# A change to a kernel

A Trainium2 kernel in Tile. Each change is traced through the code before it is run; then its result is given, and at the end why.

## The inputs

The reference program's inputs, by name, type and shape:

~~~text
x: float32 [4, 1024, 256]
ctx_1024: float32 [4, 77, 256]
_lenS2: int32 [4]
L0_attn_ln_w: float32 [256]
L0_attn_ln_b: float32 [256]
L0_attn_Wq: float32 [256, 256]
L0_attn_Wk: float32 [256, 256]
L0_attn_Wv: float32 [256, 512]
L0_attn_conv_q: float32 [256, 4]
L0_attn_conv_k: float32 [256, 4]
L0_attn_conv_v: float32 [512, 4]
L0_attn_Wb: float32 [256, 4]
L0_attn_Wa: float32 [256, 4]
L0_attn_A_log: float32 [4]
L0_attn_dt_bias: float32 [4]
L0_attn_Wg: float32 [256, 512]
L0_attn_norm_w: float32 [128]
L0_attn_Wo: float32 [512, 256]
L0_xattn_Wq: float32 [256, 1024]
L0_xattn_Wk: float32 [256, 1024]
L0_xattn_Wv: float32 [256, 1024]
L0_xattn_Wo: float32 [1024, 256]
L0_xattn_q_norm_w: float32 [64]
L0_xattn_k_norm_w: float32 [64]
L0_ffn_router_w: float32 [8, 256]
L0_ffn_gate_w: float32 [8, 256, 512]
L0_ffn_gate_b: float32 [8, 512]
L0_ffn_up_w: float32 [8, 256, 512]
L0_ffn_up_b: float32 [8, 512]
L0_ffn_down_w: float32 [8, 512, 256]
L0_ffn_down_b: float32 [8, 256]
~~~

## The kernel

This version passes the check below. Parts that the changes do not touch are left out, as marked.

~~~python
from contextlib import ExitStack, contextmanager
from itertools import chain, islice
import numpy as np
import concourse.bass as bass
import concourse.tile as tile
from concourse import mybir
from concourse._compat import with_exitstack
F32 = mybir.dt.float32
I32 = mybir.dt.int32
AF = mybir.ActivationFunctionType
ALU = mybir.AluOpType
AX = mybir.AxisListType
PSUM = bass.MemoryType.PSUM
P = 128
B, T, D = 4, 1024, 256
NS = T // P
KC = D // P
H, HK, HV = 4, 64, 128
DV = H * HV
NCH = (2 * D + DV) // P
NQK = 2 * D // P
KCONV = 4
HALO = KCONV - 1
XH, XD, SC = 16, 64, 77
XC = XH * XD // P
HH = XH // 2
HS = HH * SC
NV = (HS + P - 1) // P
NE, FF = 8, 512
FC = FF // P
EPS = 1e-5
Q = 32
NQ = P // Q
NT = (2 * B * T + NE * (P - 1)) // P
STRIDE = B * T + P
NROW = NE * STRIDE + NE * P
NF = 24
assert NF * P <= 2 * B * (NS - 2) * P - NE * (P - 1)
DX = D + 4
EW = 2 * KC * FF
EV = FC * D
B_G, B_U, B_D = 0, NE * FF, 2 * NE * FF
C_LNW, C_LNB = 0, KC
C_CONV = 2 * KC
C_XQ = C_CONV + NCH * KCONV
C_XK = C_XQ + 1
C_GB = C_XK + 1
C_UB = C_GB + NE * FC
NCOLS = C_UB + NE * FC
R_ALOG, R_DT, R_NW = 0, H, 2 * H
NROWS = 2 * H + HV
K_ID, K_LE, K_GT, K_NGE, K_ONE = range(5)
NSQ = 5
N_POS, N_PART, N_HEAD = 0, SC, SC + 1
N_ROWS = N_HEAD + 2
N_LT = N_ROWS + 2 * H * 4
N_NUM = N_LT + NE * NE
N_FREE = N_NUM + NE
N_STEP = N_FREE + NE
N_UNIT = N_STEP + max(NT, B * T // P)
NNARROW = N_UNIT + Q * Q // 2
def _consts():
    k = np.arange(P)[:, None]
    c = np.arange(P)[None, :]
    sq = np.zeros((NSQ, P, P), np.float32)
    sq[K_ID] = k == c
    sq[K_LE] = k <= c
    sq[K_GT] = k > c
    sq[K_NGE] = -1.0 * (c >= k)
    sq[K_ONE] = 1.0
    narrow = np.zeros((P, NNARROW), np.float32)
    narrow[:, N_POS : N_POS + SC] = np.arange(SC)
    narrow[:, N_PART] = np.arange(P)
    narrow[:, N_HEAD : N_HEAD + 2] = k // XD == np.arange(2)
    for r in range(2):
        for n in range(2):
            c0 = N_ROWS + (2 * r + n) * 2 * H + n * H + 2 * r
            narrow[:, c0 : c0 + 2] = k // XD == np.arange(2)
    e = np.arange(NE)
    narrow[:, N_LT : N_LT + NE * NE] = (e[None, :] < e[:, None]).reshape(-1)
    narrow[:, N_NUM : N_NUM + NE] = e
    narrow[:, N_FREE : N_FREE + NE] = e * STRIDE - 1
    narrow[:, N_STEP:N_UNIT] = np.arange(N_UNIT - N_STEP) * P
    unit = np.eye(Q, dtype=np.float32).reshape(Q // 2, 2, Q)
    narrow[: P // 2, N_UNIT:] = unit[:, 0].reshape(-1)
    narrow[P // 2 :, N_UNIT:] = unit[:, 1].reshape(-1)
    return np.ascontiguousarray(sq.transpose(1, 0, 2)), narrow
@with_exitstack
def kernel_body(ctx: ExitStack, tc: tile.TileContext, a: dict, out: bass.AP):
    nc = tc.nc
    mm = nc.tensor.matmul
    def bc(ap, shape):
        return ap.to_broadcast(shape)
    const = ctx.enter_context(tc.tile_pool(name="const", bufs=1))
    banks = ExitStack()
    ps_pool = [banks.enter_context(tc.tile_pool(name="ps", bufs=8, space=PSUM))]
    def bank(name, tag="bank", bufs=None):
        kw = {} if bufs is None else {"bufs": bufs}
        return ps_pool[0].tile([P, 512], F32, tag=tag, name=name, **kw)
    def new_banks(name, bufs, **kw):
        banks.close()
        ps_pool[0] = banks.enter_context(tc.tile_pool(name=name, bufs=bufs, space=PSUM, **kw))
    sq = const.tile([P, NSQ, P], F32, name="sq")
    nc.sync.dma_start(out=sq, in_=a["consts"])
    nw = const.tile([P, N_UNIT], F32, name="nw")
    nc.sync.dma_start(out=nw, in_=a["narrow"][:, 0:N_UNIT])
    cols = const.tile([P, NCOLS], F32, name="cols")
    nc.sync.dma_start(out=cols, in_=a["cols"])
    rows = const.tile([P, NROWS], F32, name="rows")
    nc.sync.dma_start(out=rows, in_=a["rows"])
    ident, le, gt, nge, ones = (sq[:, n, :] for n in (K_ID, K_LE, K_GT, K_NGE, K_ONE))
    rw = const.tile([P, KC, NE], F32, name="rw")
    nc.scalar.dma_start(out=rw, in_=a["rwT"].rearrange("(c p) e -> p c e", p=P))
    nhalf = const.tile([P, XH], F32, name="nhalf")
    nc.gpsimd.memset(nhalf, -0.5)
    phalf = const.tile([P, B], F32, name="phalf")
    nc.gpsimd.memset(phalf, 0.5)
    xg = tc.dram_tile([NROW, DX], F32, name="xg")
    bd = tc.dram_tile([2 * NE * FC, P], F32, name="bd")
    pbr = bank("pbr")
    nc.tensor.transpose(pbr[0 : 2 * NE * FC, 0:P], cols[:, C_GB:NCOLS], ident)
    br = const.tile([2 * NE * FC, P], F32, name="br")
    nc.vector.tensor_copy(br, pbr[0 : 2 * NE * FC, 0:P])
    nc.sync.dma_start(out=bd, in_=br)
    zero = const.tile([P, 1, DX], F32, name="zero")
    nc.gpsimd.memset(zero, 0.0)
    nc.vector.tensor_scalar_add(zero[:, 0, D : D + 1], nw[:, N_PART : N_PART + 1], float(NS * B * P))
    nc.scalar.dma_start(
        out=xg[NE * STRIDE :, :].rearrange("(r p) d -> p r d", p=P), in_=bc(zero, [P, NE, DX])
    )
    ab = tc.dram_tile([2 * NQ * B * H, Q * Q], F32, name="ab")
    ub = tc.dram_tile([2 * NQ * B * H, Q * Q], F32, name="ub")
    xd = tc.dram_tile([NS * B * P + P, D], F32, name="xd")
    nc.scalar.dma_start(out=xd[NS * B * P :, :], in_=zero[:, 0, 0:D])
    def tokens(i, src=None):
        if src is None:
            return xd[i * B * P : (i + 1) * B * P, :].rearrange("(b p) d -> p b d", b=B)
        return src[:, i * P : (i + 1) * P, :].rearrange("b p d -> p b d")
    def rsqrt(pool, src, n, eps, scale, name):
        r = pool.tile([P, n], F32, tag=name, name=name, bufs=4)
        nc.vector.tensor_scalar(r, src, scale, eps, ALU.mult, ALU.add)
        nc.gpsimd.tensor_tensor(r, r, nhalf[:, :n], ALU.pow)
        return r
    def layernorm(pool, dst, src, name):
        st = pool.tile([P, 6], F32, tag=f"st{name}", name=f"st{name}", bufs=4)
        mv = pool.tile([P, 2], F32, tag=f"mv{name}", name=f"mv{name}", bufs=4)
        nc.vector.bn_stats(st, src)
        nc.vector.bn_aggr(mv, st)
        r = rsqrt(pool, mv[:, 1:2], 1, EPS, 1.0, f"rs{name}")
        nc.vector.tensor_scalar(dst, src, mv[:, 0:1], r, ALU.subtract, ALU.mult)
    def scales(pool, mv, n, name):
        r, nm = (pool.tile([P, n], F32, tag=f"{t}{name}", name=t, bufs=4) for t in ("rs", "nm"))
        nc.vector.tensor_scalar_add(r, mv[:, :, 1], EPS)
        nc.gpsimd.tensor_tensor(r, r, nhalf[:, :n], ALU.pow)
        nc.vector.scalar_tensor_tensor(nm, mv[:, :, 0], -1.0, r, ALU.mult, ALU.mult)
        return r, nm
    alone = set()
    @contextmanager
    def in_order(*engines):
        traced = nc.cur_bb.bb.instructions
        last = traced[-1]
        yield
        first = next(k for k in reversed(range(len(traced))) if traced[k] is last) + 1
        info = mybir.DependencyInfo(mybir.DependencyClass.NoSync, mybir.DependencyReason.DATA)
        behind, fixed = {}, {}
        for ins in list(traced[first:]):
            e = ins.engine
            if e in engines:
                free = ins.name in alone
                for other in {d.get(e) for d in ((fixed,) if free else (behind, fixed))} - {None}:
                    tc.add_manual_dep(ins, other, info, reason="in order")
                behind[e] = ins.name
                if not free:
                    fixed[e] = ins.name
    def interleave(*gens):
        gens = list(gens)
        while gens:
            for g in list(gens):
                if next(g, gens) is gens:
                    gens.remove(g)
    scan_scope, proj_scope = ExitStack(), ExitStack()
    wp = scan_scope.enter_context(tc.tile_pool(name="dw", bufs=1))
    wk = scan_scope.enter_context(tc.tile_pool(name="dwk", bufs=2))
    slab = scan_scope.enter_context(tc.tile_pool(name="dslab", bufs=3))
    pj = proj_scope.enter_context(tc.tile_pool(name="pj", bufs=1, side="right"))
    wqkv = pj.tile([P, KC, NCH * P], F32, name="wqkv")
    wba = pj.tile([P, KC, 2 * H], F32, name="wba")
    off = 0
    for name, n in (("L0_attn_Wq", D), ("L0_attn_Wk", D), ("L0_attn_Wv", DV)):
        nc.scalar.dma_start(
            out=wqkv[:, :, off : off + n], in_=a[name].rearrange("(c p) n -> p c n", p=P)
        )
        off += n
    nc.scalar.dma_start(out=wba, in_=a["wba"].rearrange("(c p) n -> p c n", p=P))
    wg = wp.tile([P, KC, DV], F32, name="wg")
    nc.scalar.dma_start(out=wg, in_=a["L0_attn_Wg"].rearrange("(c p) n -> p c n", p=P))
    wo = wp.tile([P, H, D], F32, name="wo")
    nc.scalar.dma_start(out=wo, in_=a["L0_attn_Wo"].rearrange("(h p) n -> p h n", p=P))
    pnw = bank("pnw")
    nc.tensor.transpose(pnw[:, 0:P], rows[:, R_NW : R_NW + HV], ident)
    nwc = wp.tile([P, 1], F32, name="nwc")
    nc.vector.tensor_scalar_mul(nwc, pnw[:, 0:1], HV**0.5)
    nc.vector.tensor_scalar_mul(
        wo.rearrange("p h n -> p (h n)"), wo.rearrange("p h n -> p (h n)"), nwc
    )
    nega = pj.tile([P, H], F32, name="nega")
    nc.scalar.activation(nega, rows[:, R_ALOG : R_ALOG + H], AF.Exp)
    nc.vector.tensor_scalar(nega, nega, 1e30, -1.0, ALU.min, ALU.mult)
    state = []
    for b in range(B):
        s = wp.tile([P, 2, HV], F32, tag=f"state{b}", name=f"state{b}")
        nc.gpsimd.memset(s, 0.0)
        state.append(s)
    padded = []
    for j in range(4):
        z = wp.tile([P, H, P], F32, tag=f"pad{j}", name=f"pad{j}")
        nc.vector.memset(z, 0.0)
        padded.append(z)
    before = []
    def convolve(dst, c, nT):
        w0 = C_CONV + c * KCONV
        for j in range(2):
            pp = bank("pp")
            for kc in range(KC):
                mm(
                    pp[:, 0 : 2 * (HALO + P)],
                    lhsT=wqkv[:, kc, c * P : (c + 1) * P],
                    rhs=nT[:, kc, 2 * j : 2 * j + 2, :].rearrange("p b t -> p (b t)"),
                    start=kc == 0,
                    stop=kc == KC - 1,
                )
            yield
            pre = pp[:, 0 : 2 * (HALO + P)].rearrange("p (b t) -> p b t", b=2)
            ch = dst[:, 2 * j : 2 * j + 2, :]
            nc.scalar.activation(ch, pre[:, :, 0:P], AF.Identity, scale=cols[:, w0 : w0 + 1])
            for n in range(1, KCONV):
                nc.vector.scalar_tensor_tensor(
                    ch, pre[:, :, n : n + P], cols[:, w0 + n : w0 + n + 1], ch, ALU.mult, ALU.add
                )
        nc.scalar.activation(dst, dst, AF.Silu)
    def project(i, made):
        made["x"] = xi = slab.tile([P, B, D], F32, tag="xi", name="xi", bufs=3)
        nc.sync.dma_start(out=xi, in_=tokens(i, a["x"]))
        nT = slab.tile([P, KC, B, HALO + P], F32, tag="nT", name="nT")
        if i:
            nc.gpsimd.tensor_copy(nT[:, :, :, 0:HALO], before[-1][:, :, :, P:])
        else:
            nc.gpsimd.memset(nT[:, :, :, 0:HALO], 0.0)
        before.append(nT)
        mv = slab.tile([P, B, 2], F32, tag="mva", name="mva")
        for b in range(B):
            st = slab.tile([P, 6], F32, tag="sta", name="sta", bufs=4)
# ... lines 253 to 256 left out
        for b in range(B):
            n = pj.tile([P, D], F32, tag="nrm", name="nrm", bufs=4)
            nc.scalar.activation(
                n, xi[:, b, :], AF.Identity, scale=rs[:, b : b + 1], bias=nm[:, b : b + 1]
            )
            nrm.append(n)
        for c in range(KC):
            pt = bank("pt")
            for b in range(B):
                nc.tensor.transpose(
                    pt[:, b * P : (b + 1) * P], nrm[b][:, c * P : (c + 1) * P], ident
                )
            yield
            nc.scalar.activation(
                nT[:, c, :, HALO:],
                pt.rearrange("p (b t) -> p b t", b=B),
                AF.Identity,
                scale=cols[:, C_LNW + c : C_LNW + c + 1],
                bias=cols[:, C_LNB + c : C_LNB + c + 1],
            )
        pb = bank("pb")
        pba = pb[:, 0 : B * 2 * H].rearrange("p (b n) -> p b n", b=B)
        for b in range(B):
            for kc in range(KC):
                mm(
                    pba[:, b, :],
                    lhsT=nT[:, kc, b, HALO:],
                    rhs=wba[:, kc, :],
                    start=kc == 0,
                    stop=kc == KC - 1,
                )
        yield
        def small(name):
            return slab.tile([P, B, H], F32, tag=name, name=name)
        beta, za, u, s, s2, p, g = (small(n) for n in ("beta", "za", "u", "s", "s2", "p", "g"))
        nc.scalar.activation(beta, pba[:, :, 0:H], AF.Exp, scale=-1.0)
        nc.vector.tensor_tensor(
            za,
            pba[:, :, H : 2 * H],
            bc(rows[:, R_DT : R_DT + H].unsqueeze(1), [P, B, H]),
            ALU.add,
        )
        nc.vector.tensor_scalar_add(beta, beta, 1.0)
        nc.vector.reciprocal(beta, beta)
        nc.vector.scalar_tensor_tensor(u, za, -1.0, za, ALU.mult, ALU.max)
        nc.scalar.activation(u, u, AF.Exp, scale=-1.0)
        nc.vector.tensor_scalar_add(s, u, 2.0)
        nc.vector.reciprocal(s, s)
        nc.vector.tensor_tensor(s, s, u, ALU.mult)
        nc.vector.tensor_tensor(s2, s, s, ALU.mult)
        nc.vector.tensor_scalar_mul(p, s2, 1.0 / 17)
        for k in (15, 13, 11, 9, 7, 5, 3):
            nc.vector.scalar_tensor_tensor(p, p, 1.0 / k, s2, ALU.add, ALU.mult)
        nc.vector.scalar_tensor_tensor(p, p, 1.0, s, ALU.add, ALU.mult)
        nc.vector.tensor_scalar_max(za, za, 0.0)
        nc.vector.scalar_tensor_tensor(g, p, 2.0, za, ALU.mult, ALU.add)
        nc.vector.tensor_tensor(g, g, bc(nega.unsqueeze(1), [P, B, H]), ALU.mult)
        nc.vector.tensor_scalar_max(g, g, -1e30)
        kq = [slab.tile([P, 2, B, P], F32, tag=f"kq{r}", name="kq", bufs=3) for r in range(2)]
        pss = bank("pss")
        for r in range(2):
            for n in range(2):
                yield from convolve(kq[r][:, n], (1 - n) * 2 + r, nT)
                sqr = wk.tile([P, B, P], F32, tag="sqr", name="sqr", bufs=3)
                nc.scalar.activation(sqr, kq[r][:, n], AF.Square)
                yield
                o = N_ROWS + (2 * r + n) * 2 * H
                mm(
                    pss[0 : 2 * H, :],
                    lhsT=nw[:, o : o + 2 * H],
                    rhs=sqr.rearrange("p b t -> p (b t)"),
                    start=r == 0 and n == 0,
                    stop=r == 1 and n == 1,
                )
        yield
        ssT = wk.tile([P, B, P], F32, tag="sqr", name="ssT", bufs=3)
        nc.scalar.copy(ssT[0 : 2 * H].rearrange("p b t -> p (b t)"), pss[0 : 2 * H, :])
        pss = bank("psst")
        for b in range(B):
            nc.tensor.transpose(
                pss[:, b * 2 * H : (b + 1) * 2 * H], ssT[0 : 2 * H, b, :], ident[0 : 2 * H, 0 : 2 * H]
            )
        yield
        pd = bank("pd")
        for n, m in enumerate((le, gt, ones)):
            mm(
                pd[:, n * B * H : (n + 1) * B * H],
                lhsT=m,
                rhs=g.rearrange("p b h -> p (b h)"),
                start=True,
                stop=True,
            )
        yield
        ex = slab.tile([P, 3, B, H], F32, tag="ex", name="ex")
        nc.scalar.activation(ex.rearrange("p n b h -> p (n b h)"), pd[:, 0 : 3 * B * H], AF.Exp)
        el = slab.tile([P, B, 2], F32, tag="el", name="el")
        whole = ex[:, 2].rearrange("p b (r q) -> p b r q", q=2)
        for par in range(2):
            h0 = par * HK
            nc.vector.tensor_copy(el[h0 : h0 + HK], whole[h0 : h0 + HK, :, :, par])
        qw = slab.tile([P, B, 2, H], F32, tag="qw", name="qw")
        nc.vector.tensor_copy(qw[:, :, 0, :], ex[:, 0])
        nc.vector.tensor_scalar_mul(qw[:, :, 1, :], ex[:, 0], -1.0)
        eq, rk, ik, nb, cd = (small(n) for n in ("eq", "rk", "ik", "nb", "cd"))
        both = pss[:, 0 : 2 * B * H].rearrange("p (b n h) -> p n b h", n=2, b=B)
        nc.vector.tensor_scalar(eq, both[:, 1], 1e-6, EPS * HV * HK, ALU.add, ALU.mult)
        nc.vector.tensor_scalar_add(ik, both[:, 0], 1e-6)
        nc.vector.reciprocal(rk, ik)
        nc.gpsimd.tensor_tensor(ik, ik, bc(phalf.unsqueeze(2), [P, B, H]), ALU.pow)
        nc.vector.scalar_tensor_tensor(nb, beta, -1.0, rk, ALU.mult, ALU.mult)
        nc.vector.scalar_tensor_tensor(cd, ex[:, 1], -1.0, nb, ALU.mult, ALU.mult)
        made.update(nT=nT, kq=kq, g=g, nb=nb, cd=cd, ik=ik, eq=eq, el=el, qw=qw)
    def values(made):
        made["v"] = v = [slab.tile([P, B, P], F32, tag=f"v{c}", name="v", bufs=2) for c in range(H)]
        for c in range(H):
            yield from convolve(v[c], NQK + c, made["nT"])
    def work(name, shape, **kw):
        return wk.tile(shape, F32, tag=name, name=name, **kw)
    def prepare(i, b, made):
        g, kq = made["g"], made["kq"]
        ee = work("ee", [P, H, 2, P])
        nc.gpsimd.tensor_tensor(
            ee[:, :, 1, :], bc(le.unsqueeze(1), [P, H, P]), bc(g[:, b, :].unsqueeze(2), [P, H, P]), ALU.mult
        )
        yield
        pe = bank("pe")
        mm(pe, lhsT=gt, rhs=ee[:, :, 1, :], start=True, stop=True)
        nc.scalar.activation(ee[:, :, 0, :], pe.rearrange("p (h t) -> p h t", h=H), AF.Exp)
        nc.gpsimd.tensor_tensor(
            ee[:, :, 1, :], ee[:, :, 0, :], bc(nge.unsqueeze(1), [P, H, P]), ALU.mult
        )
        yield
        bp = made["bp"]
        pks = [bank("pk") for par in range(2)]
        for r in range(2):
            for par, pk in enumerate(pks):
                h0 = slice(par * HK, (par + 1) * HK)
                mm(
                    pk[:, r * 2 * P : (r + 1) * 2 * P],
                    lhsT=kq[r][h0, 0, b, :],
                    rhs=kq[r][h0, :, b, :],
                    start=True,
                    stop=True,
                )
        yield
        for par, pk in enumerate(pks):
            for r in range(2):
                h = 2 * r + par
                nc.vector.scalar_tensor_tensor(
                    bp[:, :, b * H + h],
                    pk[:, r * 2 * P : (r + 1) * 2 * P].rearrange("p (n t) -> p n t", n=2),
                    made["nb"][:, b, h : h + 1],
                    ee[:, h],
                    ALU.mult,
                    ALU.mult,
                )
    def blocks(i, made):
        n = NQ * B * H
        mine = slice((i % 2) * n, (i % 2 + 1) * n)
        def diagonal(x, j):
            return x[j * Q : (j + 1) * Q, :, j * Q : (j + 1) * Q]
        def kept(x, j):
            r0 = (i % 2) * n + j * B * H
            return x[r0 : r0 + B * H, :].rearrange("h (s t) -> s h t", s=Q)
        for j in range(NQ):
            nc.sync.dma_start(out=kept(ab, j), in_=diagonal(made["bp"][:, 0], j))
        am = slab.tile([P, Q, Q], F32, tag="am", name="am", bufs=1)
        for half in range(2):
            nc.sync.dma_start(
                out=am[half * n : (half + 1) * n].rearrange("p s t -> p (s t)"), in_=ab[mine, :]
            )
        ut = slab.tile([P, Q // 2, Q], F32, tag="ut", name="ut", bufs=1)
        pr = slab.tile([P, Q // 2, Q], F32, tag="pr", name="pr", bufs=1)
        nc.sync.dma_start(out=ut.rearrange("p r t -> p (r t)"), in_=a["narrow"][:, N_UNIT:])
        for k in range(Q - 1):
            r, w = k // 2 + 1, Q - 1 - k
            nc.vector.tensor_tensor(
                pr[:, :r, :w],
                bc(ut[:, :r, k : k + 1], [P, r, w]),
                bc(am[:, k : k + 1, k + 1 :], [P, r, w]),
                ALU.mult,
            )
            nc.vector.tensor_tensor(
                ut[:, :r, k + 1 :], ut[:, :r, k + 1 :], pr[:, :r, :w], ALU.add
            )
        for half in range(2):
            nc.sync.dma_start(
                out=ub[mine, :].rearrange("p (r q t) -> q p r t", q=2, t=Q)[half],
                in_=ut[half * n : (half + 1) * n],
            )
        for j in range(NQ):
            nc.sync.dma_start(out=diagonal(made["tt"], j), in_=kept(ub, j))
    def invert(b0, made):
        G = 2 * H
        bp, tt = made["bp"][:, 0, b0 * H : b0 * H + G], made["tt"][:, b0 * H : b0 * H + G]
        tr = work("tr", [P, G, P])
        for half in range(2):
            pw = bank("pw")
            for h in range(H):
                nc.tensor.transpose(pw[:, h * P : (h + 1) * P], tt[:, half * H + h, :], ident)
            (nc.scalar.copy if half else nc.vector.tensor_copy)(
                tr[:, half * H : (half + 1) * H].rearrange("p h t -> p (h t)"), pw
            )
        yield
        lo, hi = slice(0, Q), slice(Q, 2 * Q)
        early, late = (slice(0, Q), slice(2 * Q, 3 * Q)), (slice(Q, 2 * Q), slice(3 * Q, P))
        pl = bank("pl")
        for h in range(G):
            for e, l in zip(early, late):
                mm(
                    pl[l, h * Q : (h + 1) * Q],
                    lhsT=bp[e, h, l],
                    rhs=tr[e, h, e],
                    start=True,
                    stop=True,
                )
        yield
        p1 = work("wt", [P, G, HK])
        for n, l in enumerate(late):
            (nc.scalar.copy if n else nc.vector.tensor_copy)(
                p1[l, :, 0:Q], pl[l, 0 : G * Q].rearrange("p (h t) -> p h t", h=G)
            )
        pu = bank("pu")
        for h in range(G):
            for e, l in zip(early, late):
                mm(
                    pu[e, h * Q : (h + 1) * Q],
                    lhsT=p1[l, h, 0:Q],
                    rhs=tt[l, h, l],
                    start=True,
                    stop=True,
                )
            mm(pu[hi, h * Q : (h + 1) * Q], lhsT=tt[hi, h, hi], rhs=p1[hi, h, 0:Q], start=True, stop=True)
        yield
        pu3 = pu[:, 0 : G * Q].rearrange("p (h t) -> p h t", h=G)
        nc.vector.tensor_copy(tr[hi, :, lo], pu3[hi])
        for n, (e, l) in enumerate(zip(early, late)):
            (nc.vector.tensor_copy if n else nc.scalar.copy)(tt[e, :, l], pu3[e])
        e, l = slice(0, P // 2), slice(P // 2, P)
        pl = bank("pl")
        for h in range(G):
            mm(pl[l, h * HK : (h + 1) * HK], lhsT=bp[e, h, l], rhs=tr[e, h, e], start=True, stop=True)
        yield
        nc.scalar.copy(p1[l, :, 0:HK], pl[l, 0 : G * HK].rearrange("p (h t) -> p h t", h=G))
        pu = bank("pu")
        for h in range(G):
            mm(pu[e, h * HK : (h + 1) * HK], lhsT=p1[l, h, 0:HK], rhs=tt[l, h, l], start=True, stop=True)
        yield
        nc.vector.tensor_copy(tt[e, :, l], pu[e, 0 : G * HK].rearrange("p (h t) -> p h t", h=G))
    def scan(i, b, made):
# ... lines 507 to 560 left out
        py = bank("py")
# ... lines 562 to 609 left out
            nc.vector.scalar_tensor_tensor(
                u, u, made["el"][:, b, r : r + 1], pst[:, r * HV : (r + 1) * HV], ALU.mult, ALU.add
            )
        yield
        po3 = po.rearrange("p (h v) -> p h v", h=H)
        osq = work("sqr", [P, H, HV], bufs=3)
        nc.scalar.activation(osq, po3, AF.Square)
        so = slab.tile([P, H], F32, tag="so", name="so", bufs=4)
        nc.vector.tensor_reduce(so, osq, AX.X, ALU.add)
        nc.vector.tensor_tensor(so, so, made["eq"][:, b, :], ALU.add)
        nc.gpsimd.tensor_tensor(so, so, nhalf[:, :H], ALU.pow)
        yield
        pg = bank("pg")
        for kc in range(KC):
            mm(
                pg,
                lhsT=nT[:, kc, b, HALO:],
                rhs=wg[:, kc, :],
                start=kc == 0,
                stop=kc == KC - 1,
            )
        sg = work("sqr", [P, H, HV], bufs=3)
        nc.scalar.activation(sg, pg.rearrange("p (h v) -> p h v", h=H), AF.Silu)
        og = work("og", [P, H, HV])
        nc.vector.tensor_tensor(og, po3, bc(so.unsqueeze(2), [P, H, HV]), ALU.mult)
        nc.gpsimd.tensor_tensor(og, og, sg, ALU.mult)
        yield
        pot = bank("pot")
        for h in range(H):
            nc.tensor.transpose(pot[:, h * P : (h + 1) * P], og[:, h, :], ident)
        yield
        ot = work("qk", [P, H, P])
        nc.scalar.copy(ot.rearrange("p h t -> p (h t)"), pot)
        px = bank("px")
        for h in range(H):
            mm(px[:, 0:D], lhsT=ot[:, h, :], rhs=wo[:, h, :], start=h == 0, stop=h == H - 1)
        yield
        x1 = work("kd", [P, D])
        nc.vector.scalar_tensor_tensor(x1, made["x"][:, b, :], 2.0, px[:, 0:D], ALU.mult, ALU.add)
        st = slab.tile([P, 6], F32, tag="stb", name="stb", bufs=4)
        mv = slab.tile([P, 1, 2], F32, tag="mvb", name="mvb", bufs=4)
        nc.vector.bn_stats(st, x1)
        nc.vector.bn_aggr(mv[:, 0], st)
        rs, nm = scales(slab, mv, 1, "b")
        nc.scalar.activation(x1, x1, AF.Identity, scale=rs, bias=nm)
        nc.sync.dma_start(out=tokens(i)[:, b, :], in_=x1)
    made = [{} for _ in range(NS)]
    tts = []
    for j in range(2):
        tt = wp.tile([P, B * H, P], F32, tag=f"tt{j}", name=f"tt{j}")
        nc.gpsimd.memset(tt, 0.0)
        tts.append(tt)
    def prepared(i):
        made[i]["bp"] = slab.tile([P, 2, B * H, P], F32, tag="bp", name="bp", bufs=2)
        made[i]["tt"] = tts[i % 2]
        gens = [prepare(i, b, made[i]) for b in range(B)]
        interleave(*(chain(*gens[n::2]) for n in range(2)))
        blocks(i, made[i])
    def inverts(i):
        return [invert(b, made[i]) for b in range(0, B, 2)]
    def scans(i):
        return [
            chain(scan(i, b, made[i]), scan(i, b + 1, made[i])) for b in range(0, B, 2)
        ]
    interleave(project(0, made[0]))
    prepared(0)
    interleave(values(made[0]), project(1, made[1]))
    interleave(*inverts(0))
    for i in range(NS - 1):
        prepared(i + 1)
        ahead = project(i + 2, made[i + 2]) if i + 2 < NS else iter(())
        interleave(*scans(i), chain(values(made[i + 1]), islice(ahead, 9)))
        interleave(*inverts(i + 1), ahead)
    proj_scope.close()
    w_scope = ExitStack()
    xkv = w_scope.enter_context(tc.tile_pool(name="xkv", bufs=1, side="right"))
    xwk = xkv.tile([P, KC, XH * XD], F32, name="xwk")
    def xload(w, n):
        nc.sync.dma_start(out=w, in_=a[f"L0_xattn_{n}"].rearrange("(c p) n -> p c n", p=P))
    xload(xwk, "Wk")
    interleave(*scans(NS - 1))
    scan_scope.close()
    new_banks("xps", 2)
    lk = ctx.enter_context(tc.tile_pool(name="lk", bufs=1))
    wdn = lk.tile([P, NE * EV], F32, name="wdn")
    ball = lk.tile([P, B_D + NE * D], F32, name="ball")
    c0 = KC * XH * XD
    c1 = c0 + XC * B * 2 * SC
    xwq = wdn[:, 0:c0].rearrange("p (c n) -> p c n", c=KC)
    kbd = wdn[:, c0:c1].rearrange("p (b c s) -> p b c s", b=B, s=2 * SC)
    vo = ball.rearrange("p (b c n) -> p b c n", b=B, n=D)
    x_scope, xk_scope = ExitStack(), ExitStack()
    sp = x_scope.enter_context(tc.tile_pool(name="sp", bufs=1))
    rp = x_scope.enter_context(tc.tile_pool(name="rp", bufs=1))
    tp = x_scope.enter_context(tc.tile_pool(name="tp", bufs=1))
    xk = xk_scope.enter_context(tc.tile_pool(name="xk", bufs=1))
    cp = w_scope.enter_context(tc.tile_pool(name="cp", bufs=2, side="right"))
    xwv = cp.tile([P, KC, XH * XD], F32, name="xwv", bufs=1)
    xwo = cp.tile([P, XC, D], F32, name="xwo", bufs=1)
    cx = cp.tile([SC, B, D], F32, name="cx", bufs=1)
    nc.sync.dma_start(out=cx, in_=a["ctx_1024"].rearrange("b s d -> s b d"))
    leni = xk.tile([P, B], I32, name="leni")
    nc.sync.dma_start(out=leni, in_=a["lens"])
    xload(xwv, "Wv")
    xload(xwo, "Wo")
    xload(xwq, "Wq")
    def slab_in(pool, i):
        xs = pool.tile([P, B, DX], F32, tag="xs", name="xs", bufs=4)
        nc.sync.dma_start(out=xs[:, :, 0:D], in_=tokens(i))
        return xs
    slabs = [slab_in(sp, i) for i in range(4)]
    nc.gpsimd.memset(kbd, 0.0)
    lens = xk.tile([P, B], F32, name="lens")
    nc.vector.tensor_copy(lens, leni)
    alive = xk.tile([SC, B], F32, name="alive")
    nc.vector.tensor_scalar(alive, lens[:SC], nw[:SC, N_PART : N_PART + 1], None, ALU.is_gt)
    bias = xk.tile([P, B, SC], F32, name="bias")
    for b in range(B):
        nc.vector.tensor_scalar(
            bias[:, b, :], nw[:, N_POS : N_POS + SC], lens[:, b : b + 1], -1e30, ALU.is_ge, ALU.mult
        )
    wqk = xk.tile([P, 1], F32, name="wqk")
    nc.vector.tensor_tensor(wqk, cols[:, C_XQ : C_XQ + 1], cols[:, C_XK : C_XK + 1], ALU.mult)
    cT = cp.tile([P, KC, B * SC], F32, name="cT", bufs=1)
    for c in range(KC):
        pt = bank("pc", "pt")
        for b in range(B):
            nc.tensor.transpose(
                pt[:, b * SC : (b + 1) * SC], cx[:, b, c * P : (c + 1) * P], ident[:SC, :SC]
            )
        nc.vector.tensor_copy(cT[:, c, :], pt[:, 0 : B * SC])
    def keys(b):
        for j in range(2):
# ... lines 743 to 753 left out
            ksq = cp.tile([SC, HH, XD], F32, tag="ksq", name="ksq")
            nc.scalar.activation(ksq, pk3, AF.Square)
            ks = cp.tile([SC, HH], F32, tag="ks", name="ks")
            nc.vector.tensor_reduce(ks, ksq, AX.X, ALU.add)
            kr = cp.tile([SC, HH], F32, tag="kr", name="kr")
# ... lines 759 to 761 left out
            kn = cp.tile([SC, HH, XD], F32, tag="kn", name="kn")
# ... lines 763 to 779 left out
    NP = HH // 2
    wide = NV * P + 2 * SC
    vz = [cp.tile([P, NP * wide], F32, name=f"vz{n}", bufs=1) for n in range(2)]
    nc.gpsimd.memset(vz[0], 0.0)
    nc.vector.memset(vz[1], 0.0)
    def projected():
        for half in range(2):
            vT = cp.tile([P, NP, B * SC], F32, tag="vT", name="vT", bufs=1)
# ... lines 788 to 800 left out
            for b in range(B):
# ... lines 802 to 811 left out
                for c in range(NV):
# ... lines 813 to 827 left out
                    else:
                        nc.vector.tensor_copy(dst, po[:, 0:D])
    interleave(*(keys(b) for b in range(B)), projected())
    w_scope.close()
    ek = ctx.enter_context(tc.tile_pool(name="ek", bufs=1, side="right"))
    wall = ek.tile([P, NE * EW], F32, name="wall")
# ... lines 834 to 839 left out
    xp = xk_scope.enter_context(tc.tile_pool(name="xp", bufs=2))
    xq_scope = ExitStack()
    xq = xq_scope.enter_context(tc.tile_pool(name="xq", bufs=2, side="right"))
    units = [{"i": i, "b": b, "half": half} for i in range(NS) for b in range(B) for half in range(2)]
    LAST = HS - (NV - 1) * P
    def tokens_turned(t):
        if t["half"] == 0:
            x = slabs[t["i"]][:, t["b"], 0:D]
            pt = bank("pxt", "pt")
            for c in range(KC):
                nc.tensor.transpose(pt[:, c * P : (c + 1) * P], x[:, c * P : (c + 1) * P], ident)
            xT = xq.tile([P, KC, P], F32, tag="xT", name="xT")
            nc.scalar.copy(xT.rearrange("p c t -> p (c t)"), pt[:, 0 : KC * P])
            t["xT"] = t["next"]["xT"] = xT
    def queries(t):
# ... lines 855 to 864 left out
        t["qs"] = qs = xq.tile([P, HH * XD], F32, tag="qs", name="qs")
        nc.scalar.copy(qs, pq)
        t["qsq"] = qsq = xq.tile([P, HH, XD], F32, tag="qsq", name="qsq")
        nc.scalar.activation(qsq, pq.rearrange("p (h d) -> p h d", d=XD), AF.Square)
    def norms(t):
        t["rq"] = rq = xp.tile([P, HH], F32, tag="rq", name="rq", bufs=4)
        nc.vector.tensor_reduce(rq, t["qsq"], AX.X, ALU.add)
        nc.vector.tensor_scalar_add(rq, rq, XD * EPS)
        nc.gpsimd.tensor_tensor(rq, rq, nhalf[:, :HH], ALU.pow)
    def turned_queries(t):
        pt = bank("pqt", "pt")
        for c in range(HH // 2):
            nc.tensor.transpose(
                pt[:, c * P : (c + 1) * P],
                t["qs"][:, c * P : (c + 1) * P],
                ident,
            )
        t["qT"] = qT = xq.tile([P, HH // 2, P], F32, tag="qT", name="qT")
        nc.scalar.copy(qT.rearrange("p c t -> p (c t)"), pt)
    def scores(t):
        b, half, qT = t["b"], t["half"], t["qT"]
        t["sc"] = sc = xp.tile([P, HH, SC], F32, tag="sc", name="sc", bufs=5)
        for g in range(2):
            ps = bank("psc", "psc", 2)
            for c in range(2):
                mm(
                    ps[:, c * 2 * SC : (c + 1) * 2 * SC],
                    lhsT=qT[:, 2 * g + c, :],
                    rhs=kbd[:, b, half * XC // 2 + 2 * g + c, :],
# ... lines 894 to 896 left out
            nc.vector.tensor_tensor(
                sc[:, 4 * g : 4 * g + 4, :],
                ps[:, 0 : 4 * SC].rearrange("p (h s) -> p h s", s=SC),
                bc(bias[:, b : b + 1, :], [P, 4, SC]),
                ALU.add,
            )
        t["ntop"] = ntop = xp.tile([P, HH], F32, tag="ntop", name="ntop", bufs=3)
        nc.vector.tensor_reduce(ntop, sc, AX.X, ALU.max, negate=True)
        nc.vector.tensor_tensor(ntop, ntop, t["rq"], ALU.mult)
    def exponentials(t):
        sc = t["sc"]
        for h in range(HH):
            nc.scalar.activation(
                sc[:, h], sc[:, h], AF.Exp, scale=t["rq"][:, h : h + 1], bias=t["ntop"][:, h : h + 1]
            )
    def shares(t):
        sc = t["sc"]
        den = xp.tile([P, HH], F32, tag="den", name="den", bufs=3)
        nc.vector.tensor_reduce(den, sc, AX.X, ALU.add)
        nc.vector.reciprocal(den, den)
        nc.gpsimd.tensor_tensor(sc, sc, bc(den.unsqueeze(2), [P, HH, SC]), ALU.mult)
    def turned_weights(t):
        sc = t["sc"].rearrange("p h s -> p (h s)")
        t["aT"] = aT = xp.tile([P, NV, P], F32, tag="aT", name="aT")
        for c0, c1 in ((0, NV - 1), (NV - 1, NV)):
            pt = bank("pat", "pat", 2)
            for c in range(c0, c1):
                w = P if c < NV - 1 else LAST
                nc.tensor.transpose(pt[:w, (c - c0) * P : (c - c0 + 1) * P], sc[:, c * P : c * P + w], ident)
            w = P if c0 == 0 else LAST
            nc.scalar.copy(
                aT[:w, c0:c1, :].rearrange("p c t -> p (c t)"), pt[:w, 0 : (c1 - c0) * P]
            )
    def outputs(t):
# ... lines 931 to 934 left out
        for c in range(NV):
            w = P if c < NV - 1 else LAST
            mm(
                px[:, 0:D],
                lhsT=aT[:w, c, :],
                rhs=vo[:w, b, half * NV + c, :],
                start=half == 0 and c == 0,
                stop=half == 1 and c == NV - 1,
            )
    def added(t):
        if t["half"] == 1:
            x = slabs[t["i"]][:, t["b"], 0:D]
            nc.vector.tensor_tensor(x, x, t["px"][:, 0:D], ALU.add)
            st = xp.tile([P, 6], F32, tag="stc", name="stc")
            t["mv"] = mv = xp.tile([P, 2], F32, tag="mvc", name="mvc")
            nc.vector.bn_stats(st, x)
            nc.vector.bn_aggr(mv, st)
            t["rs"] = rsqrt(xp, mv[:, 1:2], 1, EPS, 1.0, "rsc")
    def normed(t):
        if t["half"] == 1:
            x = slabs[t["i"]][:, t["b"], 0:D]
            nc.vector.tensor_scalar(x, x, t["mv"][:, 0:1], t["rs"], ALU.subtract, ALU.mult)
    slots = ek.tile([P, NS, B, 2], I32, name="slots")
    free = ek.tile([P, NE], F32, name="free")
    nc.vector.tensor_copy(free, nw[:, N_FREE : N_FREE + NE])
    ahead = ek.tile([P, B + 1, NE], F32, name="ahead")
    nc.vector.memset(ahead, 0.0)
    spare = ["pt"]
    def route(i):
        xs = slabs[i]
        nc.sync.dma_start(out=tokens(i), in_=xs[:, :, 0:D])
        xT = rp.tile([P, KC, B * P], F32, tag="xT", name="xT3")
# ... lines 967 to 985 left out
        pw = rp.tile([P, B, NE], F32, tag="pw", name="pw")
        red = rp.tile([P, B], F32, tag="red", name="red")
        def over(x):
            return bc(x.unsqueeze(2), [P, B, NE])
# ... lines 990 to 996 left out
        big, same = (rp.tile([P, B, NE, NE], F32, tag=n, name=n) for n in ("big", "same"))
        pj_, pe_ = bc(pw.unsqueeze(2), [P, B, NE, NE]), bc(pw.unsqueeze(3), [P, B, NE, NE])
        lt = nw[:, N_LT : N_LT + NE * NE].rearrange("p (o e j) -> p o e j", o=1, e=NE)
        nc.vector.tensor_tensor(big, pj_, pe_, ALU.is_gt)
        nc.vector.tensor_tensor(same, pj_, pe_, ALU.is_equal)
# ... lines 1002 to 1004 left out
        rank = rp.tile([P, B, NE], F32, tag="rank", name="rank")
        nc.vector.tensor_reduce(rank, big, AX.X, ALU.add)
        sel = rp.tile([P, 3, B, NE], F32, tag="sel", name="sel")
# ... lines 1008 to 1010 left out
        for b in range(B):
            nc.vector.tensor_tensor(ahead[:, b + 1], ahead[:, b], sel[:, 2, b, :], ALU.add)
        yield
        pc = bank("pcount", spare[0])
        n = B * NE
        mm(pc[:, 0 : n + NE], lhsT=ones, rhs=ahead.rearrange("p b e -> p (b e)"), start=True, stop=False)
        mm(pc[:, 0:n], lhsT=le, rhs=sel[:, 2].rearrange("p b e -> p (b e)"), start=False, stop=True)
        got = rp.tile([P, B, 2, NE], F32, tag="got", name="got")
        pair = sel[:, 0:2].rearrange("p k b e -> p b k e")
        nc.vector.tensor_tensor(got, pair, bc(pw.unsqueeze(2), [P, B, 2, NE]), ALU.mult)
        share = rp.tile([P, B, 2], F32, tag="share", name="share")
        nc.vector.tensor_reduce(share, got, AX.X, ALU.add)
# ... lines 1023 to 1026 left out
        nc.vector.tensor_scalar(
            xs[:, :, D], nw[:, N_STEP : N_STEP + B], nw[:, N_PART : N_PART + 1], float(i * B * P), ALU.add, ALU.add
        )
        first = rp.tile([P, B, NE], F32, tag="first", name="first")
        number = nw[:, N_NUM : N_NUM + NE].unsqueeze(1)
        nc.vector.tensor_tensor(first, sel[:, 0], bc(number, [P, B, NE]), ALU.mult)
        nc.vector.tensor_reduce(xs[:, :, D + 1], first, AX.X, ALU.add)
        yield
        place = rp.tile([P, B, NE], F32, tag="place", name="place")
# ... lines 1036 to 1041 left out
        nc.vector.tensor_tensor(free, free, pc[:, n : n + NE], ALU.add)
        nc.vector.tensor_tensor(got, pair, bc(place.unsqueeze(2), [P, B, 2, NE]), ALU.mult)
        at = rp.tile([P, B, 2], F32, tag="at", name="at")
        nc.vector.tensor_reduce(at, got, AX.X, ALU.add)
# ... lines 1046 to 1057 left out
        if i + 4 < NS:
            slabs.append(slab_in(sp, i + 4))
    def apart(ins, group):
        ins = getattr(ins, "ins", ins)
        tc.declare_no_dep(ins, group=group, reason="rows of its own")
        tc.add_to_no_dep_group(group, ins)
    tabs = []
    def table(name, upto, n, w, row0):
        steps = nw[:, N_STEP : N_STEP + n]
        past = tp.tile([P, n, NE], F32, name=f"past{name}")
        nc.vector.scalar_tensor_tensor(
# ... lines 1069 to 1075 left out
        ex_, row = ek.tile([P, n], F32, name=f"tex{name}"), tp.tile([P, n], F32, name=f"trow{name}")
# ... lines 1077 to 1083 left out
        ei, ri = (ek.tile([P, n], I32, name=f"{t}{name}") for t in ("ei", "ri"))
        nc.vector.tensor_copy(ei, ex_)
        nc.vector.tensor_copy(ri, row)
        tabs.append((ei, ri, ex_))
        yield
    def small8(name):
        return tp.tile([P, NE], F32, name=name)
    def whole_tiles(name, dst, op, j0, n):
        count, full = small8(f"count{name}"), tp.tile([P, NE, n], F32, name=f"full{name}")
        nc.vector.tensor_tensor(count, free, nw[:, N_FREE : N_FREE + NE], ALU.subtract)
        nc.vector.tensor_tensor(
            full,
            bc(count.unsqueeze(2), [P, NE, n]),
            bc(nw[:, N_STEP + j0 : N_STEP + j0 + n].unsqueeze(1), [P, NE, n]),
            op,
        )
        nc.vector.tensor_reduce(dst, full, AX.X, ALU.add)
    def summed(upto, nt):
        sq8 = tp.tile([P, NE, NE], F32, tag="sq8", name="sq8")
        lt = nw[:, N_LT : N_LT + NE * NE].rearrange("p (e j) -> p e j", e=NE)
        nc.vector.tensor_tensor(sq8, bc(nt.unsqueeze(1), [P, NE, NE]), lt, ALU.mult)
        nc.vector.tensor_reduce(upto, sq8, AX.X, ALU.add)
        nc.vector.tensor_tensor(upto, upto, nt, ALU.add)
    upa, na, more = (ek.tile([P, NE], F32, name=n) for n in ("upa", "na", "more"))
    def first_table():
# ... lines 1109 to 1118 left out
        nc.vector.tensor_tensor(more[:, : NE - 1], more[:, : NE - 1], na[:, 1:], ALU.add)
        yield from table("a", upa, NF, w, 0.0)
    def last_table():
        nt, w, upb = small8("ntb"), small8("wb"), small8("upb")
        whole_tiles("b", nt, ALU.is_gt, 0, T * B // P)
        yield
        nc.vector.tensor_tensor(nt, nt, na, ALU.subtract)
        summed(upb, nt)
        yield
        nc.vector.tensor_tensor(w, more, nt, ALU.subtract)
        nc.vector.tensor_scalar(w, w, 1.0 * P, float(STRIDE), ALU.mult, ALU.add)
        row0 = small8("row0")
        nc.vector.tensor_scalar_mul(row0[:, 0:1], na[:, 0:1], 1.0 * P)
        yield from table("b", upb, NT - NF, w, row0[:, 0:1])
    def down_weights(e):
        nc.sync.dma_start(
            out=wdn[:, e * EV : (e + 1) * EV].rearrange("p (c n) -> p c n", n=D),
            in_=a["L0_ffn_down_w"][e].rearrange("(c p) n -> p c n", p=P),
        )
    def biases(b):
        n0, n1 = b * 2 * NV * D, (b + 1) * 2 * NV * D
        m = min(n1, B_D)
        nc.sync.dma_start(
            out=ball[:, n0:m].rearrange("p (n c) -> p n c", c=P),
            in_=bc(bd[n0 // P : m // P, :].rearrange("(o n) c -> o n c", o=1), [P, (m - n0) // P, P]),
        )
        if m < n1:
            nc.sync.dma_start(
                out=ball[:, B_D:],
                in_=bc(a["L0_ffn_down_b"].rearrange("(o e) d -> o (e d)", o=1), [P, NE * D]),
            )
    def follow(n):
        last = N - 2 * B
        if n == N - 1 - 6:
            for e in (*range(c0 // EV), NE - 1):
                down_weights(e)
        for b in range(B):
            if n + 4 == last + 2 * b + 1:
                for e in range(c0 // EV, NE - 1):
                    if c0 + b * XC * 2 * SC < min((e + 1) * EV, c1) <= c0 + (b + 1) * XC * 2 * SC:
                        down_weights(e)
            if n == last + 2 * b + 1:
                biases(b)
    SP, PE, DVE, ACT, POOL = (
# ... lines 1163 to 1165 left out
    def fetch(j):
        t = st[j]
        tab = tabs[j >= NF]
        k = j - (j >= NF) * NF
        t["table"] = [x[:, k : k + 1] for x in tab]
        t["row"] = nc.values_load(
            t["table"][1][0:1], engines=(SP,), min_val=0, max_val=NROW - P,
            skip_runtime_bounds_check_because="a row of its table",
        )
        t["x"] = mp.tile([P, DX], F32, tag="mx", name="mx", bufs=8)
        nc.sync.dma_start(out=t["x"], in_=xg[bass.ds(t["row"], P), :])
    def turned(j):
        t = st[j]
        pt = bank("pmx", spare[0])
        for c in range(KC):
            nc.tensor.transpose(pt[:, c * P : (c + 1) * P], t["x"][:, c * P : (c + 1) * P], ident)
        t["xT"] = mp.tile([P, KC, P], F32, tag="mxT", name="mxT", bufs=4)
        nc.scalar.copy(t["xT"].rearrange("p c n -> p (c n)"), pt[:, 0 : KC * P])
    N, routing = len(units), iter(())
    for t, behind in zip(units, units[1:]):
        t["next"] = behind
    parts = (
        (shares, 2), (added, -1), (scores, 4), (exponentials, 3), (turned_weights, 1), (norms, 5), (normed, -1),
# ... lines 1189 to 1191 left out
    with in_order(PE, DVE, ACT, POOL, SP):
        for n in range(-7, N + 1):
# ... lines 1194 to 1199 left out
            if n == N - 4:
                for _ in listing:
                    pass
                xq_scope.close()
                mp = ctx.enter_context(tc.tile_pool(name="mp", bufs=1, side="right"))
# ... lines 1205 to 1209 left out
            m = n - 1
            if m >= 0 and m % (2 * B) == 2 * B - 1:
                for _ in routing:
                    pass
                routing = route(m // (2 * B))
                if m // (2 * B) == NS - 2:
# ... lines 1216 to 1219 left out
    ep = ctx.enter_context(tc.tile_pool(name="ep", bufs=2, side="right"))
    def zero_rows():
        behind = ek.tile([P, NE], I32, name="behind")
        nc.vector.tensor_scalar_add(behind, free, 1.0)
        for e in range(NE):
            row = nc.values_load(
                behind[0:1, e : e + 1], engines=(SP,), min_val=0, max_val=NROW - P,
                skip_runtime_bounds_check_because="within the expert's rows and the tile behind them",
            )
            apart(nc.sync.dma_start(out=xg[bass.ds(row, P), :], in_=zero[:, 0, :]), "scatter")
            yield
    def hidden(j):
# ... lines 1232 to 1236 left out
        pg, pu = bank("pgt"), bank("pup")
        for ps, off in ((pg, 0), (pu, KC * FF)):
            for c in range(KC):
                mm(
                    ps,
                    lhsT=t["xT"][:, c, :],
                    rhs=wall[:, bass.ds(e * EW + off + c * FF, FF)],
# ... lines 1244 to 1246 left out
        sg = ep.tile([P, FF], F32, tag="sg", name="sge", bufs=2)
# ... lines 1248 to 1250 left out
        t["h"] = ep.tile([P, FF], F32, tag="mh", name="mh", bufs=2)
        nc.vector.tensor_tensor(t["h"], pu, sg, ALU.mult)
    def turn_h(j):
        t = st[j]
        pt = bank("pmh")
        for f in range(FC):
            nc.tensor.transpose(pt[:, f * P : (f + 1) * P], t["h"][:, f * P : (f + 1) * P], ident)
        t["hT"] = ep.tile([P, FC, P], F32, tag="mhT", name="mhT", bufs=3)
        nc.scalar.copy(t["hT"].rearrange("p c n -> p (c n)"), pt)
    def down(j):
# ... lines 1261 to 1271 left out
        e0, w = t["x"][:, D + 1 : D + 2], ep.tile([P, 2], F32, tag="mw", name="mw", bufs=6)
# ... lines 1273 to 1280 left out
        row = ep.tile([P, 1], I32, tag="mrow", name="mrow", bufs=6)
        nc.vector.tensor_copy(row, t["x"][:, D : D + 1])
        y = ep.tile([P, D], F32, tag="my", name="my", bufs=4)
# ... lines 1284 to 1291 left out
        )
    routing = chain(routing, zero_rows(), last_table())
    with in_order(DVE):
        for j in range(NT + 3):
# ... lines 1296 to 1298 left out
            for _ in range(2):
                next(routing, None)
    assert len(tabs) == 2
    x_scope.close()
    lp = ctx.enter_context(tc.tile_pool(name="lp", bufs=1))
    eps = ek.tile([P, 1], F32, name="eps")
    nc.vector.memset(eps, EPS)
    sums = [lp.tile([P, B, D], F32, tag="xs", name="xs", bufs=NS) for i in range(NS)]
    for i in range(NS):
        (nc.scalar if i % 2 else nc.sync).dma_start(out=sums[i], in_=tokens(i))
    def combine(i):
        xs = sums[i]
        mv = ep.tile([P, B, 2], F32, tag="mv", name="mv")
        for b in range(B):
            x = xs[:, b, :]
            st = ep.tile([P, 6], F32, tag="st", name="st", bufs=4)
            nc.vector.bn_stats(st, x)
            nc.vector.bn_aggr(mv[:, b], st)
        r, nm = (ep.tile([P, B], F32, tag=n, name=n) for n in ("r", "nm"))
# ... lines 1318 to 1330 left out
    for i in range(NS):
        combine(i)
    banks.close()
_WHOLE = [
    "x",
# ... lines 1336 to 1350 left out
def _laid_out(inputs):
    g = {k: np.asarray(v) for k, v in inputs.items()}
    def columns(v, n):
        return np.asarray(v).reshape(n, P).T
    conv = np.concatenate([g[f"L0_attn_conv_{n}"] for n in "qkv"], axis=0)
    cols = np.concatenate(
        [
# ... lines 1358 to 1360 left out
            np.tile(g["L0_xattn_q_norm_w"], P // XD).reshape(P, 1),
            np.tile(g["L0_xattn_k_norm_w"], P // XD).reshape(P, 1),
# ... lines 1363 to 1370 left out
    arrays["rows"] = np.tile(row[None, :], (P, 1))
    arrays["lens"] = np.tile(g["_lenS2"][None, :], (P, 1))
# ... lines 1373 to 1376 left out
def kernel(**inputs):
    import concourse.bacc as _bacc
    from concourse.bass_utils import run_bass_kernel_spmd as _run
    nc = _bacc.Bacc("TRN2", target_bir_lowering=False, num_devices=1)
    arrays = _laid_out(inputs)
    args = {
        k[3:]: nc.dram_tensor(k, v.shape, mybir.dt.from_np(v.dtype), kind="ExternalInput").ap()
        for k, v in arrays.items()
    }
    out = nc.dram_tensor("out_0", (B, T, D), F32, kind="ExternalOutput").ap()
# ... lines 1387 to 1391 left out
~~~

## The check

Each version is built for the chip and then run in the instruction-level simulator with its race detector on. The run must end, and the outputs must be finite and agree with the reference within bounds. A version can fail by a data race, a semaphore race, a deadlock, NaN or inf, wrong values, a read of memory that it has not written, or a refusal by the build. The simulator fills memory that was never written with NaN and refuses most reads of bytes that still belong to an earlier tile. Tile gives a tile its slot at its first write; tiles of one tag take their slots in the order in which the code first writes them, while other ready work may be reordered; a deadlock over slots is found when the kernel is built. The race detector takes semaphore waits and drains, with what follows from them, as order. Queue order serves between TensorE's matmuls and transposes, except in the row-tile case below; on another engine it does not order a compute instruction's write after an earlier compute instruction's read, whatever the distance. It also counts as data races, when nothing orders them, two engines on one PSUM bank and 32-partition quadrant, reads included; two matmuls from different row tiles of one tiling mode into one bank and quadrant; and two Pool instructions in which different Q7 cores both read or both write the same 16 partitions, the cores being counted from each operand's start partition. A wait on an engine's compute instruction covers its earlier compute instructions. Most reads of SBUF or PSUM bytes last written under another tensor's name are refused, padding included.

## Change 1, to the kernel above

~~~diff
--- before.py
+++ after.py
@@ -93,7 +93,7 @@
         return ap.to_broadcast(shape)
     const = ctx.enter_context(tc.tile_pool(name="const", bufs=1))
     banks = ExitStack()
-    ps_pool = [banks.enter_context(tc.tile_pool(name="ps", bufs=8, space=PSUM))]
+    ps_pool = [banks.enter_context(tc.tile_pool(name="ps", bufs=7, space=PSUM))]
     def bank(name, tag="bank", bufs=None):
         kw = {} if bufs is None else {"bufs": bufs}
         return ps_pool[0].tile([P, 512], F32, tag=tag, name=name, **kw)
@@ -172,12 +172,16 @@
                 behind[e] = ins.name
                 if not free:
                     fixed[e] = ins.name
-    def interleave(*gens):
+    def rounds(*gens):
         gens = list(gens)
         while gens:
             for g in list(gens):
                 if next(g, gens) is gens:
                     gens.remove(g)
+            yield
+    def interleave(*gens):
+        for _ in rounds(*gens):
+            pass
     scan_scope, proj_scope = ExitStack(), ExitStack()
     wp = scan_scope.enter_context(tc.tile_pool(name="dw", bufs=1))
     wk = scan_scope.enter_context(tc.tile_pool(name="dwk", bufs=2))
@@ -313,25 +317,31 @@
         nc.vector.tensor_tensor(g, g, bc(nega.unsqueeze(1), [P, B, H]), ALU.mult)
         nc.vector.tensor_scalar_max(g, g, -1e30)
         kq = [slab.tile([P, 2, B, P], F32, tag=f"kq{r}", name="kq", bufs=3) for r in range(2)]
-        pss = bank("pss")
+        pss = bank("pss", "pss", 1)
+        sqrs = []
+        def lengths(k):
+            o = N_ROWS + k * 2 * H
+            mm(
+                pss[0 : 2 * H, :],
+                lhsT=nw[:, o : o + 2 * H],
+                rhs=sqrs[k].rearrange("p b t -> p (b t)"),
+                start=k == 0,
+                stop=k == 3,
+            )
         for r in range(2):
             for n in range(2):
                 yield from convolve(kq[r][:, n], (1 - n) * 2 + r, nT)
                 sqr = wk.tile([P, B, P], F32, tag="sqr", name="sqr", bufs=3)
                 nc.scalar.activation(sqr, kq[r][:, n], AF.Square)
+                sqrs.append(sqr)
+                if len(sqrs) > 1:
+                    lengths(len(sqrs) - 2)
                 yield
-                o = N_ROWS + (2 * r + n) * 2 * H
-                mm(
-                    pss[0 : 2 * H, :],
-                    lhsT=nw[:, o : o + 2 * H],
-                    rhs=sqr.rearrange("p b t -> p (b t)"),
-                    start=r == 0 and n == 0,
-                    stop=r == 1 and n == 1,
-                )
+        lengths(3)
         yield
         ssT = wk.tile([P, B, P], F32, tag="sqr", name="ssT", bufs=3)
         nc.scalar.copy(ssT[0 : 2 * H].rearrange("p b t -> p (b t)"), pss[0 : 2 * H, :])
-        pss = bank("psst")
+        pss = bank("psst", "pss", 1)
         for b in range(B):
             nc.tensor.transpose(
                 pss[:, b * 2 * H : (b + 1) * 2 * H], ssT[0 : 2 * H, b, :], ident[0 : 2 * H, 0 : 2 * H]
@@ -663,7 +673,8 @@
         made[i]["bp"] = slab.tile([P, 2, B * H, P], F32, tag="bp", name="bp", bufs=2)
         made[i]["tt"] = tts[i % 2]
         gens = [prepare(i, b, made[i]) for b in range(B)]
-        interleave(*(chain(*gens[n::2]) for n in range(2)))
+        for pair in (gens[0:2], gens[2:4]):
+            yield from rounds(*pair)
         blocks(i, made[i])
     def inverts(i):
         return [invert(b, made[i]) for b in range(0, B, 2)]
@@ -671,15 +682,19 @@
         return [
             chain(scan(i, b, made[i]), scan(i, b + 1, made[i])) for b in range(0, B, 2)
         ]
+    SOME, MOST = 9, 15
     interleave(project(0, made[0]))
-    prepared(0)
-    interleave(values(made[0]), project(1, made[1]))
+    interleave(prepared(0))
+    ahead = project(1, made[1])
+    interleave(values(made[0]), islice(ahead, MOST))
     interleave(*inverts(0))
     for i in range(NS - 1):
-        prepared(i + 1)
+        behind = ahead
         ahead = project(i + 2, made[i + 2]) if i + 2 < NS else iter(())
-        interleave(*scans(i), chain(values(made[i + 1]), islice(ahead, 9)))
-        interleave(*inverts(i + 1), ahead)
+        interleave(
+            *scans(i), chain(behind, prepared(i + 1), values(made[i + 1]), islice(ahead, SOME))
+        )
+        interleave(*inverts(i + 1), islice(ahead, MOST - SOME))
     proj_scope.close()
     w_scope = ExitStack()
     xkv = w_scope.enter_context(tc.tile_pool(name="xkv", bufs=1, side="right"))
~~~

### Trace

1. The hunks in order.
- Pool "ps": tag `bank` goes from 8 PSUM slots to 7.
- `rounds` becomes a generator with one yield per round, and `interleave` drains it.
- `pss` and `psst` move to tag "pss" with 1 slot. The matmul on `sqr` number k moves behind the Square of number k+1, and `lengths(3)` comes after the loop. Touched: tag `sqr` (pool `wk`, 3 slots).
- `prepared` becomes a generator over the pairs (0,1) and (2,3).
- The schedule: `project` is cut after 9 and 15 steps. Its tail (`behind`) and `prepared(i + 1)` now run beside `scans(i)`.

2. PSUM space. Seven `bank` slots plus one `pss` slot, each [P, 512] fp32 or 2 KiB, make 8 banks. The Trainium skill, "PSUM — Partial Sum Buffer", gives 8 banks per partition, so the pool fits exactly.

3. Values of `lengths`. Here k = 2r+n, so `o` and `sqrs[k]` match the old pairing. `start` falls on k=0 and `stop` on k=3. The calls come in order 0, 1, 2 inside the loop and 3 after it. `pss` has its own bank, so no other `start=True` clears its bits.

4. Yields of `project`.
- Two yields for `pt` (1, 2), then one for `pb` (3). Lines 253 to 256 are left out.
- Each (r,n) gives 2 yields from `convolve` plus 1.
- Step 6: Square into sqr0. Step 9: sqr1 and `lengths(0)`. Step 12: sqr2 and `lengths(1)`. Step 15: sqr3 and `lengths(2)`.
- Step 16: `lengths(3)`. Step 17: `ssT` and the `psst` transposes. Step 18: `pd`. The last step does `made.update`.
- So SOME=9 cuts with sqr1 written and unread, and MOST=15 cuts with sqr3 written and unread.

5. Python order. `prepare` reads `made["g"]`, `made["kq"]` and `made["nb"]`. In `chain(behind, prepared(i + 1), values(...), ...)` the tail runs to `made.update` first, so the keys exist. For i=0, `behind` is project(1) after 15 steps. For i=5, `ahead` is project(7). For i=6, `ahead` is empty and `behind` finishes project(7). Every projection is therefore completed.

6. Tag "pss", one slot. Can two tiles need it at once?
- `psst` waits for `pss`, whose only reader is `nc.scalar.copy(ssT...)`, traced earlier in the same step.
- `psst` is read into `eq` and `ik` at the end of `behind`.
- The next `pss` is first written at step 9 of `ahead`, later in the same chain.
- Each release precedes the next first write.

7. Tag `sqr`, three slots, shared by `sqr`, `ssT`, and the scan's `osq` and `sg`. What is held at each write?
- Prologue, no scan: sqr0 is read one group later, so two tiles are live at most. `ssT` follows `lengths(3)`.
- Loop trip 0, start: sqr3 of project(1) is live. Round 1 traces `lengths(3)` and round 2 traces `ssT` with its readers. The scans' `osq` lies after lines 507 to 609, which are left out.
- End of the chain: sqr0 is live from step 6 to step 9 of `ahead`. Two scan chains each write `osq` and read it in the same step (`tensor_reduce(so, osq...)`). `sg` is likewise read in its own step by `tensor_tensor(og, og, sg)`.
- So one long-lived tile plus one short-lived tile is the traced maximum, or two plus none at step 9.
- sqr1 crosses into `inverts`, which uses `tr` and `wt`, not `sqr`.
- If slots went strictly by turns, the third `sqr` write after sqr0 would wait on `lengths(0)`, traced later. That needs at least two scan writes within the three rounds from step 6 to step 9, since `sqr1` is itself a `sqr` write traced ahead of `lengths(0)`.
- The chain length is 3 (tail) + 2×5 (`prepared`; each `prepare` has 4 yields plus a closing round) + 8 (`values`) + 9 = 30 rounds, so steps 6 to 9 fall near rounds 27 to 30.
- Whether the scans still write `sqr` then depends on the left-out yields. With allocation from a free pool, a short tile's release suffices.

8. Tag `bank`, seven slots, with `prepare` now beside the scans. What is held across a yield?
- `pe` is read in its own step.
- `pks = [bank("pk") for par in range(2)]` is held over one yield, for two `prepare` generators at once: 4 banks.
- That leaves 3 banks for two scan chains.
- Printed scan lines: `po` is held from before the `osq` step to `og`, two steps, with `pg` added inside the `og` step. Then `pot` is held over a yield, and `px` is written while `pot` is read, then held.
- If both scans hold `po` (2) while 4 `pk` are live, that makes 6, and the first `pg` is the 7th. It is read by its Silu in that step and released before the second `pg`.
- With `po`, `pst` or `py` held together per chain, two chains could need 4 or more, for a total of 8.
- In that case the eighth write waits for a release. The `pk` readers, `scalar_tensor_tensor(bp...)`, depend only on the `pk` matmuls, `ee` and `nb`, none of which wait on the scan. Since other ready work may be reordered, those four banks drain and the scan proceeds.
- A cycle needs a blocked first write while all seven banks wait on that write or on later ones. Scans alone would then hold nearly all seven. The old schedule had 8 slots, with `pss` live at islice step 9 or a `pp` beside it, so the scans already ran with fewer than 8.
- The risk remains but does not close into a cycle on the printed lines.

9. Tiles with longer lives in `slab`, default 3 slots.
- `bp`, 2 slots: bp(i+1) is written during scans(i), and bp(i−1) was finished by scans(i−1).
- `tts[(i+1) % 2]` was last read by scans(i−1). It is the same tile object, so Tile orders the `blocks` DMA after those reads.
- `xi`, `nT`, `kq` and `beta` have i, i+1 and i+2 live, as in the old code with `islice(ahead, 9)`.
- `ex`, `eq`, `el` and `qw` are now written later, with two live.
- `v`, 2 slots: v(i) and v(i+1).
- `ee`, 2 slots: two generators at once, and the second pair follows the first pair's reads.
- `am`, `ut` and `pr` are used whole inside `blocks`.

10. Order of `blocks` and `inverts`. `blocks(i+1)` runs when `rounds` of the second pair ends, inside the chain. `interleave` drains the chain before `inverts(i + 1)` reads `tt` and `bp`. `proj_scope.close()` comes after project(7) ends in trip 6. No new operand form appears, and all waits are generated by Tile from traced accesses.

11. Weighing. No fault is certain on the printed lines. The possible failure is a slot deadlock at build, on `bank` (7 slots) or `sqr` (3 slots), depending on the hidden part of `scan`. The riskiest new access is the four `pk` banks beside two scans. It is closed by the `scalar_tensor_tensor(bp[:, :, b * H + h], pk...)` reads, which free them without needing the scan. The version is expected to pass, with a deadlock as the next most likely result.

Verdict before the run: it passes the check (chance of passing: 62 in 100).

### Result

The version passed the check.

## Why change 1 passed

A near version read memory that it had not written, or went out of bounds:

~~~text
RuntimeError: Attempt to read data for sbuf tensor bp_328 (id: 66) accessed memory that's partially uninitialized
~~~

From that version to this one:

~~~diff
--- before.py
+++ after.py
@@ -173,5 +173,5 @@
                 if not free:
                     fixed[e] = ins.name
-    def interleave(*gens):
+    def rounds(*gens):
         gens = list(gens)
         while gens:
@@ -179,4 +179,8 @@
                 if next(g, gens) is gens:
                     gens.remove(g)
+            yield
+    def interleave(*gens):
+        for _ in rounds(*gens):
+            pass
     scan_scope, proj_scope = ExitStack(), ExitStack()
     wp = scan_scope.enter_context(tc.tile_pool(name="dw", bufs=1))
@@ -671,6 +675,5 @@
         gens = [prepare(i, b, made[i]) for b in range(B)]
         for pair in (gens[0:2], gens[2:4]):
-            for _ in zip(*pair):
-                yield
+            yield from rounds(*pair)
         blocks(i, made[i])
     def inverts(i):
~~~

The place most likely to break is the rewritten `prepared`, which must trace every step of each `prepare`. A `prepare` has three yields, and its writes of `bp`, `nc.vector.scalar_tensor_tensor(bp[:, :, b * H + h], ...)`, stand after the last one. They are traced only by a fourth `next` call, the one that ends the generator. `rounds` gives every generator that call, because it drops `g` only on `if next(g, gens) is gens`.

The near version used `for _ in zip(*pair): yield`. By Python's rule `zip` stops when its first generator ends. On the fourth round b=0 writes its `bp` columns and ends, and b=1 never gets its fourth call; the same holds for b=2 and b=3. With H = 4, indices 4 to 7 and 12 to 15 of the 16 along `B * H` stay unwritten. `blocks` then runs `nc.sync.dma_start(out=kept(ab, j), in_=diagonal(made["bp"][:, 0], j))` over all 16. The message names `bp_328` as "partially uninitialized"; it does not name the reader, which is likely this DMA. The rule comes from the code and the message.

The slot counts also held: the build found no deadlock with 7 `bank` slots, 1 `pss` slot and 3 `sqr` slots. A run on the chip: not run.

The trace in hindsight. Step 7 counted "4 yields plus a closing round", and step 10 placed `blocks` after `rounds` ends; neither tied that round to the `bp` writes.
Step 7: "8 (`values`)" took eight rounds; `values`' last `convolve` ends in the round that starts `ahead`, and each `chain` member's closing code shares a round. Recount: tail 3 yields, `prepared` 2×4 = 8, `values` 8, then 9, which makes 28 rounds, not 30; steps 6 to 9 of `ahead` fall in rounds 25 to 28.
Step 8: "`po` is held ... two steps" and the `pst`/`py` count rested on left-out `scan` lines; step 7's `sqr` timing likewise. The pass settles both deadlock doubts for the build.
Step 7 is false in its count: `prepare` has 3 yields, not 4, so each pair takes 4 rounds, not 5. Step 9 overcounts `beta` and `ex`: they are not passed to `made.update` and are last read at the end of `project`, so `beta` does not have three live, nor `ex` two. Neither error bears on the result.

To carry over. When generators that trace kernel code are driven by a new helper, check that each one is run to its end, since code after the last `yield` is traced only by the closing `next`. For generators with equally many yields, `zip` gives that call to the first generator only.
